# Vector-engine scheduling of the V ones column and of the last feed-forward's normalisation, with a semaphore and line-wrap cleanup

A Trainium2 kernel in raw Bass, reviewed for correctness before it was run.

## The reference

~~~python
import numpy as np
import jax
import jax.numpy as jnp
def _softmax(x, axis=-1):
    return jax.nn.softmax(x, axis=axis)
def _gelu(x):
    return jax.nn.gelu(x, approximate=True)
def _silu(x):
    return jax.nn.silu(x)
def _sigmoid(x):
    return jax.nn.sigmoid(x)
def _layernorm(x, axis=-1, eps=1e-05):
    m = jnp.mean(x, axis=axis, keepdims=True)
    v = jnp.var(x, axis=axis, keepdims=True)
    return (x - m) / jnp.sqrt(v + eps)
def _scatter_add(tgt, idx, src, axis=0):
    return tgt.at[idx].add(src)
def _segment_sum(src, seg, n):
    return jax.ops.segment_sum(src, seg, n)
kernel_name = 'mk_flamingo_gated_d2_seqx_r4_0fda9f'
def setup_inputs(seed: int=0):
    np.random.seed(seed)
    _w = jnp.asarray
    def _rec_inputs():
        import jax
        import jax.numpy as jnp
        _rk = jax.random.key(seed)
        x = 7.22e-05 + 1 * jax.random.normal(jax.random.fold_in(_rk, 1), (16, 256, 256), jnp.float32)
        _lenS = 256 - jax.random.randint(jax.random.fold_in(_rk, 7), (16,), 0, max(1, 256 // 4) + 1, jnp.int32)
        _lenS2 = 77 - jax.random.randint(jax.random.fold_in(_rk, 8), (16,), 0, max(1, 77 // 4) + 1, jnp.int32)
        _ctx_1024P = jax.random.normal(jax.random.fold_in(_rk, 11), (16, 16, 256), jnp.float32)
        _ctx_1024c = jax.random.dirichlet(jax.random.fold_in(_rk, 511), 0.3 * jnp.ones((16,), jnp.float32), (16, 77))
        _ctx_1024t = jnp.einsum('bsk,bkd->bsd', _ctx_1024c, _ctx_1024P)
        _ctx_1024t = _ctx_1024t * jax.lax.rsqrt(jnp.mean(jnp.square(_ctx_1024t)) + 1e-12) * 0.953939
        ctx_1024 = 4.13588e-05 + 0.999923 * (_ctx_1024t + 0.3 * jax.random.normal(jax.random.fold_in(_rk, 611), (16, 77, 256), jnp.float32))
        _validS = jnp.arange(256)[None, :] < _lenS[:, None]
        _validS2 = jnp.arange(77)[None, :] < _lenS2[:, None]
        _causal = jnp.tril(jnp.ones((256, 256), dtype=bool))
        mask_BxS2_bf0 = jnp.logical_not(jnp.ones((16, 77), dtype=bool))
        _g = jax.random.normal(jax.random.fold_in(_rk, 9001), (2, 2), jnp.float32)
        _g = jnp.sign(_g) * jnp.maximum(jnp.abs(_g), 1.0) + (_g == 0) * 1.0
        g_xattn = _g[0]
        g_ffn = _g[1]
        return (x, ctx_1024, mask_BxS2_bf0, g_xattn, g_ffn)
    x, ctx_1024, mask_BxS2_bf0, g_xattn, g_ffn = _rec_inputs()
    def _L0_xattn_setup():
        import jax, jax.numpy as jnp
        import numpy as np
        N_HEADS = 16
        DIM = 256
        HEAD_DIM = DIM // N_HEADS
        def _split_heads(t):
            B, S, _ = t.shape
            return t.reshape(B, S, N_HEADS, HEAD_DIM).transpose(0, 2, 1, 3)
        key = jax.random.key(seed)
        ks = jax.random.split(key, 12)
        B, S = (4, 512)
        scale = 1.0 / np.sqrt(DIM)
        inp = {'x': jax.random.normal(ks[0], (B, S, DIM), jnp.float32), 'memory': jax.random.normal(ks[1], (B, S, DIM), jnp.float32), 'mask': jnp.zeros((B, S), jnp.bool_), 'wq': jax.random.normal(ks[2], (DIM, DIM), jnp.float32) * scale, 'bq': jnp.zeros((DIM,), jnp.float32), 'wk': jax.random.normal(ks[3], (DIM, DIM), jnp.float32) * scale, 'bk': jnp.zeros((DIM,), jnp.float32), 'wv': jax.random.normal(ks[4], (DIM, DIM), jnp.float32) * scale, 'bv': jnp.zeros((DIM,), jnp.float32), 'wo': jax.random.normal(ks[5], (DIM, DIM), jnp.float32) * scale, 'bo': jnp.zeros((DIM,), jnp.float32)}
        return inp
    _L0_xattn_all = _L0_xattn_setup()
    _L0_xattn_in = {k: v for k, v in _L0_xattn_all.items() if k in ('wq', 'bq', 'wk', 'bk', 'wv', 'bv', 'wo', 'bo')}
    del _L0_xattn_all
    def _L0_ffn_setup():
        import jax, jax.numpy as jnp
        import numpy as np
        D = 256
        H = 256
        E = 8
        K = 2
        I = 2 * 256
        ROUTE_SCALE = 1.0
        key = jax.random.key(seed)
        ks = jax.random.split(key, 12)
        s = lambda *sh: 1.0 / np.sqrt(sh[-1])
        return {'x': jax.random.normal(ks[0], (1, 512, D), jnp.float32), 'gate_w': jax.random.normal(ks[1], (E, D), jnp.float32) * s(E, D), 'w1': jax.random.normal(ks[2], (E, H, D), jnp.float32) * s(H, D), 'b1': jax.random.normal(ks[3], (E, H), jnp.float32) * 0.01, 'w2': jax.random.normal(ks[4], (E, D, H), jnp.float32) * s(D, H), 'b2': jax.random.normal(ks[5], (E, D), jnp.float32) * 0.01, 'w3': jax.random.normal(ks[6], (E, H, D), jnp.float32) * s(H, D), 'b3': jax.random.normal(ks[7], (E, H), jnp.float32) * 0.01, 'sw1': jax.random.normal(ks[8], (I, D), jnp.float32) * s(I, D), 'sw2': jax.random.normal(ks[9], (I, D), jnp.float32) * s(I, D), 'sw3': jax.random.normal(ks[10], (D, I), jnp.float32) * s(D, I)}
    _L0_ffn_all = _L0_ffn_setup()
    _L0_ffn_in = {k: v for k, v in _L0_ffn_all.items() if k in ('gate_w', 'w1', 'b1', 'w2', 'b2', 'w3', 'b3', 'sw1', 'sw2', 'sw3')}
    del _L0_ffn_all
    def _L1_xattn_setup():
        import jax, jax.numpy as jnp
        import numpy as np
        EMBED = 256
        HEADS = 16
        HEAD_DIM = EMBED // HEADS
        key = jax.random.key(seed)
        ks = jax.random.split(key, 8)
        B, S = (2, 512)
        return {'values': jax.random.normal(ks[0], (B, S, EMBED), jnp.float32), 'keys': jax.random.normal(ks[1], (B, S, EMBED), jnp.float32), 'query': jax.random.normal(ks[2], (B, S, EMBED), jnp.float32), 'Wv': jax.random.normal(ks[3], (EMBED, EMBED), jnp.float32) * EMBED ** (-0.5), 'Wk': jax.random.normal(ks[4], (EMBED, EMBED), jnp.float32) * EMBED ** (-0.5), 'Wq': jax.random.normal(ks[5], (EMBED, EMBED), jnp.float32) * EMBED ** (-0.5), 'Wo': jax.random.normal(ks[6], (EMBED, EMBED), jnp.float32) * EMBED ** (-0.5), 'bo': jnp.zeros((EMBED,), jnp.float32)}
    _L1_xattn_all = _L1_xattn_setup()
    _L1_xattn_in = {k: v for k, v in _L1_xattn_all.items() if k in ('Wv', 'Wk', 'Wq', 'Wo', 'bo')}
    del _L1_xattn_all
    def _L1_ffn_setup():
        import jax, jax.numpy as jnp
        import numpy as np
        N_EXPERTS = 16
        TOPK = 2
        CAPACITY_FACTOR = 1.0
        EPS_GATE = 1e-06
        LN_EPS = 1e-05
        key = jax.random.key(seed)
        ks = jax.random.split(key, 8)
        B, S, D, F, E = (4, 512, 256, 1024, N_EXPERTS)
        Fp = F // E
        s = 0.02
        return {'x': jax.random.normal(ks[0], (B, S, D), dtype=jnp.float32), 'wg': s * jax.random.normal(ks[1], (D, E), dtype=jnp.float32), 'bg': jnp.zeros((E,), dtype=jnp.float32), 'w1': s * jax.random.normal(ks[2], (E, D, Fp), dtype=jnp.float32), 'b1': jnp.zeros((E, Fp), dtype=jnp.float32), 'w2': s * jax.random.normal(ks[3], (E, Fp, D), dtype=jnp.float32), 'b2': jnp.zeros((E, D), dtype=jnp.float32), 'gamma': jnp.ones((D,), dtype=jnp.float32), 'beta': jnp.zeros((D,), dtype=jnp.float32)}
    _L1_ffn_all = _L1_ffn_setup()
    _L1_ffn_in = {k: v for k, v in _L1_ffn_all.items() if k in ('wg', 'bg', 'w1', 'b1', 'w2', 'b2', 'gamma', 'beta')}
    del _L1_ffn_all
    return {'x': x, 'ctx_1024': ctx_1024, 'mask_BxS2_bf0': mask_BxS2_bf0, 'g_xattn': g_xattn, 'g_ffn': g_ffn, 'L0_xattn_wq': _L0_xattn_in['wq'], 'L0_xattn_bq': _L0_xattn_in['bq'], 'L0_xattn_wk': _L0_xattn_in['wk'], 'L0_xattn_bk': _L0_xattn_in['bk'], 'L0_xattn_wv': _L0_xattn_in['wv'], 'L0_xattn_bv': _L0_xattn_in['bv'], 'L0_xattn_wo': _L0_xattn_in['wo'], 'L0_xattn_bo': _L0_xattn_in['bo'], 'L0_ffn_gate_w': _L0_ffn_in['gate_w'], 'L0_ffn_w1': _L0_ffn_in['w1'], 'L0_ffn_b1': _L0_ffn_in['b1'], 'L0_ffn_w2': _L0_ffn_in['w2'], 'L0_ffn_b2': _L0_ffn_in['b2'], 'L0_ffn_w3': _L0_ffn_in['w3'], 'L0_ffn_b3': _L0_ffn_in['b3'], 'L0_ffn_sw1': _L0_ffn_in['sw1'], 'L0_ffn_sw2': _L0_ffn_in['sw2'], 'L0_ffn_sw3': _L0_ffn_in['sw3'], 'L1_xattn_Wv': _L1_xattn_in['Wv'], 'L1_xattn_Wk': _L1_xattn_in['Wk'], 'L1_xattn_Wq': _L1_xattn_in['Wq'], 'L1_xattn_Wo': _L1_xattn_in['Wo'], 'L1_xattn_bo': _L1_xattn_in['bo'], 'L1_ffn_wg': _L1_ffn_in['wg'], 'L1_ffn_bg': _L1_ffn_in['bg'], 'L1_ffn_w1': _L1_ffn_in['w1'], 'L1_ffn_b1': _L1_ffn_in['b1'], 'L1_ffn_w2': _L1_ffn_in['w2'], 'L1_ffn_b2': _L1_ffn_in['b2'], 'L1_ffn_gamma': _L1_ffn_in['gamma'], 'L1_ffn_beta': _L1_ffn_in['beta']}
def reference(x, ctx_1024, mask_BxS2_bf0, g_xattn, g_ffn, L0_xattn_wq, L0_xattn_bq, L0_xattn_wk, L0_xattn_bk, L0_xattn_wv, L0_xattn_bv, L0_xattn_wo, L0_xattn_bo, L0_ffn_gate_w, L0_ffn_w1, L0_ffn_b1, L0_ffn_w2, L0_ffn_b2, L0_ffn_w3, L0_ffn_b3, L0_ffn_sw1, L0_ffn_sw2, L0_ffn_sw3, L1_xattn_Wv, L1_xattn_Wk, L1_xattn_Wq, L1_xattn_Wo, L1_xattn_bo, L1_ffn_wg, L1_ffn_bg, L1_ffn_w1, L1_ffn_b1, L1_ffn_w2, L1_ffn_b2, L1_ffn_gamma, L1_ffn_beta):
    import jax
    import jax.numpy as jnp
    def _L0_xattn_ref(x, memory, mask, wq, bq, wk, bk, wv, bv, wo, bo):
        import jax, jax.numpy as jnp
        import numpy as np
        N_HEADS = 16
        DIM = 256
        HEAD_DIM = DIM // N_HEADS
        def _split_heads(t):
            B, S, _ = t.shape
            return t.reshape(B, S, N_HEADS, HEAD_DIM).transpose(0, 2, 1, 3)
        B, Sq, _ = x.shape
        q = _split_heads(x @ wq.T + bq) / np.sqrt(HEAD_DIM)
        k = _split_heads(memory @ wk.T + bk)
        v = _split_heads(memory @ wv.T + bv)
        logit = jnp.einsum('bhqd,bhkd->bhqk', q, k)
        m = mask[:, None, None, :]
        logit = jnp.where(m, -jnp.inf, logit)
        weights = jax.nn.softmax(logit, axis=-1)
        out = jnp.einsum('bhqk,bhkd->bhqd', weights, v)
        out = out.transpose(0, 2, 1, 3).reshape(B, Sq, DIM)
        return out @ wo.T + bo
    def _L0_ffn_ref(x, gate_w, w1, b1, w2, b2, w3, b3, sw1, sw2, sw3):
        import jax, jax.numpy as jnp
        import numpy as np
        D = 256
        H = 256
        E = 8
        K = 2
        I = 2 * 256
        ROUTE_SCALE = 1.0
        B, S, _ = x.shape
        xt = x.reshape(-1, D)
        logits = xt @ gate_w.T
        scores = jax.nn.softmax(logits.astype(jnp.float32), axis=-1)
        top_vals, idx = jax.lax.top_k(scores, K)
        weights = jnp.take_along_axis(scores, idx, axis=1).astype(x.dtype) * ROUTE_SCALE
        xs = xt[:, None, :] * weights[:, :, None]
        y = jnp.zeros_like(xt)
        for e in range(E):
            mask = (idx == e).astype(x.dtype)
            h = jax.nn.silu(jnp.einsum('tkd,hd->tkh', xs, w1[e]) + b1[e])
            x2 = jnp.einsum('tkh,dh->tkd', h, w2[e]) + b2[e]
            x3 = jnp.einsum('tkd,hd->tkh', xs, w3[e]) + b3[e]
            y = y + jnp.sum(x2 * x3 * mask[:, :, None], axis=1)
        z = jax.nn.silu(xt @ sw1.T) * (xt @ sw2.T) @ sw3.T
        return (y + z).reshape(B, S, D)
    def _L1_xattn_ref(values, keys, query, Wv, Wk, Wq, Wo, bo):
        import jax, jax.numpy as jnp
        import numpy as np
        EMBED = 256
        HEADS = 16
        HEAD_DIM = EMBED // HEADS
        N, Q, _ = query.shape
        v = (values @ Wv.T).reshape(N, -1, HEADS, HEAD_DIM)
        k = (keys @ Wk.T).reshape(N, -1, HEADS, HEAD_DIM)
        q = (query @ Wq.T).reshape(N, -1, HEADS, HEAD_DIM)
        energy = jnp.einsum('nqhd,nkhd->nhqk', q, k)
        attn = jax.nn.softmax(energy / HEAD_DIM ** 0.5, axis=-1)
        out = jnp.einsum('nhqk,nkhd->nqhd', attn, v).reshape(N, Q, EMBED)
        return out @ Wo.T + bo
    def _L1_ffn_ref(x, wg, bg, w1, b1, w2, b2, gamma, beta):
        import jax, jax.numpy as jnp
        import numpy as np
        N_EXPERTS = 16
        TOPK = 2
        CAPACITY_FACTOR = 1.0
        EPS_GATE = 1e-06
        LN_EPS = 1e-05
        B, S, D = x.shape
        E = wg.shape[1]
        capacity = int(CAPACITY_FACTOR * B)
        scores = jax.nn.softmax(x @ wg + bg, axis=-1)
        _, top_i = jax.lax.top_k(scores, TOPK)
        mask = jax.nn.one_hot(top_i, E, dtype=scores.dtype).sum(-2)
        masked = scores * mask
        denom = masked.sum(0, keepdims=True) + EPS_GATE
        route = masked / denom * capacity
        route_e = jnp.transpose(route, (2, 0, 1))
        max_len = S // 2
        _, seq_ids = jax.lax.top_k(route_e, max_len)
        seq_ids = jnp.sort(seq_ids, axis=-1)
        b_idx = jnp.arange(B)[None, :, None]
        xg = x[b_idx, seq_ids]
        h = jnp.einsum('ebld,edf->eblf', xg, w1) + b1[:, None, None, :]
        h = jax.nn.gelu(h, approximate=False)
        out = jnp.einsum('eblf,efd->ebld', h, w2) + b2[:, None, None, :]
        outs = jnp.zeros_like(x).at[b_idx, seq_ids].add(out)
        z = x + outs
        mu = z.mean(-1, keepdims=True)
        var = ((z - mu) ** 2).mean(-1, keepdims=True)
        return (z - mu) / jnp.sqrt(var + LN_EPS) * gamma + beta
    x = x + jnp.tanh(g_xattn[0]) * _L0_xattn_ref(_layernorm(x, axis=-1), ctx_1024, mask_BxS2_bf0, L0_xattn_wq, L0_xattn_bq, L0_xattn_wk, L0_xattn_bk, L0_xattn_wv, L0_xattn_bv, L0_xattn_wo, L0_xattn_bo)
    x = x + jnp.tanh(g_ffn[0]) * _L0_ffn_ref(_layernorm(x, axis=-1), L0_ffn_gate_w, L0_ffn_w1, L0_ffn_b1, L0_ffn_w2, L0_ffn_b2, L0_ffn_w3, L0_ffn_b3, L0_ffn_sw1, L0_ffn_sw2, L0_ffn_sw3)
    x = x + jnp.tanh(g_xattn[1]) * _L1_xattn_ref(ctx_1024, ctx_1024, _layernorm(x, axis=-1), L1_xattn_Wv, L1_xattn_Wk, L1_xattn_Wq, L1_xattn_Wo, L1_xattn_bo)
    x = x + jnp.tanh(g_ffn[1]) * _L1_ffn_ref(_layernorm(x, axis=-1), L1_ffn_wg, L1_ffn_bg, L1_ffn_w1, L1_ffn_b1, L1_ffn_w2, L1_ffn_b2, L1_ffn_gamma, L1_ffn_beta)
    return x
_drawn_inputs = setup_inputs
def setup_inputs(seed=0):
    import zlib
    import numpy as np
    out = dict(_drawn_inputs(seed))
    spreads = {'g_ffn': (-1.0, 0.2),
     'L0_xattn_bq': (0.0, 0.1),
     'L0_xattn_bk': (0.0, 0.8),
     'L0_xattn_bv': (0.0, 0.1),
     'L0_xattn_bo': (0.0, 0.1),
     'L1_xattn_bo': (0.0, 0.1),
     'L1_ffn_bg': (0.0, 0.1),
     'L1_ffn_b1': (0.0, 0.1),
     'L1_ffn_b2': (0.0, 0.1),
     'L1_ffn_gamma': (1.0, 0.2),
     'L1_ffn_beta': (0.0, 0.1)}
    factors = {'L0_ffn_b1': 6.655, 'L0_ffn_b2': 4.316, 'L0_ffn_b3': 5.388}
    for name, (base, spread) in spreads.items():
        noise = np.random.default_rng([zlib.crc32(name.encode()), seed]).standard_normal(out[name].shape)
        drawn = base * np.exp(spread * noise) if base else spread * noise
        out[name] = jnp.asarray(drawn.astype(out[name].dtype))
    for name, factor in factors.items():
        out[name] = (out[name] * factor).astype(out[name].dtype)
    return out
~~~

## The kernel before

This version passed the check below.

Parts that the change does not touch are left out, as marked.

~~~python
from contextlib import ExitStack
import concourse.bass as bass
from concourse import mybir
ALU = mybir.AluOpType
ACT = mybir.ActivationFunctionType
F32 = mybir.dt.float32
BF16 = mybir.dt.bfloat16
F16 = mybir.dt.float16
F32R = mybir.dt.float32r
U8 = mybir.dt.uint8
AX = mybir.AxisListType
P = 128
B, S, D = 16, 256, 256
SK = 77
H, HD = 16, 16
KC = D // P
NT = B * S // P
TB = S // P
GT = 4
NG = NT // GT
GN = GT * P
HG = 4
# ... lines 23 to 27 left out
KVN = 412
TOP = S // 2
EPS = 1e-5
EPS_GATE = 1e-6
NEG = -1e30
RSTEPS = 17
CST = 2 * P + HG + 2 * E1 + 2 * KC + C1 + 3 * E0 * KC + KC * E0 + KC * E1
BCST = 5 * D + E1 + 4
PARTS = ((1, 0), (0, 1), (0, 0))
def build(nc, a, out):
    ctx = ExitStack()
    with ctx:
        def sb(name, shape, dt=F32):
            return ctx.enter_context(nc.sbuf_tensor(name, shape, dt))
        def sem(name):
            return ctx.enter_context(nc.semaphore(name))
        X = sb("X", [P, NT, D])
        cst = sb("cst", [P, CST])
        o = [0]
        def const(n):
            o[0] += n
            return cst[:, o[0] - n:o[0]]
# ... lines 50 to 89 left out
        def tmp(stack, name, shape, dt=F32):
            return stack.enter_context(nc.sbuf_tensor(name, shape, dt))[(slice(None),) * len(shape)]
        with over() as att:
# ... lines 93 to 116 left out
            PT = tmp(att, "PT", [SK, 4, 2, 4, P], F16)
# ... lines 118 to 137 left out
        with over() as f1:
# ... lines 139 to 151 left out
            smT = tmp(f1, "smT", [E1, NT * P])
            route = tmp(f1, "route", [P, 2, S])
            rden = tmp(f1, "rden", [P, S])
            selb = tmp(f1, "selb", [P, 2, S], BF16)
            selT = smT[:, 0:B * S // 2].bitcast(BF16).rearrange("p (b s) -> p b s", b=B)
            selg = [tmp(f1, f"selg{k}", [E1, GN], BF16) for k in range(2)]
            hgf = tmp(f1, "hgf", [P, 2, GN])
            hmf = tmp(f1, "hmf", [P, 2, GN])
            hm = tmp(f1, "hm", [P, 2, 2, GN], F32R)
            z = tmp(f1, "z", [P, GT, D])
            zs = tmp(f1, "zs", [P, 4, GT])
            zraw = tmp(f1, "zraw", [P, GT, 6])
            zmean = tmp(f1, "zmean", [P, GT])
            zrstd = tmp(f1, "zrstd", [P, GT])
        ps = ctx.enter_context(nc.psum_tensor("ps", [P, 8, 512], F32))
        L = {n: sem("ld_" + n) for n in ("const", "small", "x0", "x1", "kv", "attn0", "shared", "feed0", "attn1", "ctx1", "feed1", "late")}
        Le = [sem(f"ld_expert{e}") for e in range(E0)]
        names = """prep cst tanh stc stat statc wsh wsl csh csl kps kcp kl vps vf vh vl vm vp vc vmk
            xn xnTps xnT xl qps q ql kbd sc mx sub ex ph pl ptps pt pv osum rec on oTps oT ol y res res2 bn
            stg chk fxn fxTps fxT fxf fxl lps rst rex sel0 pTps pTc gA gAs gB gG gGh gGl zps zcp
            pps pb mb ups u hf hh hl x3ps x3 x3m x2ps x23 acc yps0 fres fbn wh wl sh sl rws b2
            lgps lgc rst1 rex1 smps smc rt dps tk sel selT selR selg hps gelu mps hm hmh hml hmr yps z zbn zst zmn
            zpow zn zo out bsp msk""".split()
        s = {n: sem("s_" + n) for n in names}
        def wait(e, key, v):
            if isinstance(v, int) and v <= 0:
                return
            e.wait_ge(s[key], v)
        def tile_of(x, t):
            return x[:, t, :] if isinstance(t, int) else x[:, bass.ds(t, 1), :].rearrange("p a d -> p (a d)")
        def col(x, t):
# ... lines 183 to 191 left out
        def _(sp):
            def ld(key, dst, src):
                sp.dma_start(dst, src).then_inc(L[key], 16)
            ld("attn0", wattn_raw[:, :, 1, :], a["wattn0"])
            ld("kv", ctx_raw[:, 1], a["ctxT"])
# ... lines 197 to 206 left out
            for e in range(E0):
                sp.dma_start(w0_raw[:, e, :, 1, :], a["feed0"][:, e]).then_inc(Le[e], 16)
            wait(sp, "fres", NG)
            ld("attn1", wattn_raw[:, :, 1, :], a["wattn1"])
# ... lines 211 to 224 left out
            for g in range(NG):
                wait(sp, "zo", 2 * (g + 1))
                sp.dma_start(out[:, GT * g:GT * (g + 1), :], X[:, GT * g:GT * (g + 1), :]).then_inc(s["out"], 16)
            wait(sp, "out", 16 * NG)
        @block.gpsimd
        def _(pool):
# ... lines 231 to 236 left out
            pool.wait_ge(s["cst"], 3)
            def split(key, n, hi, lo, src):
                pool.tensor_copy(hi, src).then_inc(s[key], 1)
                wait(pool, key, n + 1)
                pool.tensor_tensor(lo, src, hi, ALU.subtract).then_inc(s[key], 1)
            def attention(l):
                base = NT * l
# ... lines 244 to 279 left out
            rsqrt(2)
            def feed0(g, first=False):
                for e in range(E0):
                    n = g * E0 + e
                    if first and e + 2 < E0:
                        expert_lo(e + 2)
                    for hf in range(2):
# ... lines 287 to 290 left out
                        wait(pool, "x23", 2 * n + hf + 1)
                        pool.tensor_tensor(yT[:, hf, :], yT[:, hf, :], x23[:, hf, :], ALU.add).then_inc(s["acc"], 1)
            def feed0_weights():
                wait(pool, "sh", 1)
# ... lines 295 to 310 left out
            rsqrt(4)
            pool.wait_ge(L["feed1"], 32)
            split("wl", E0, w1f[:, 0, :], w1f[:, 1, :], w1f_raw[:, 1, :])
            split("wl", E0 + 2, w2f[:, 0, :], w2f[:, 1, :], w2f_raw[:, 1, :])
            def feed1(g, k):
                wait(pool, "yps", g + (-1))
                pool.tensor_copy(selg[k], span(selT.rearrange("e b s -> e (b s)"), g * GN, GN)).then_inc(s["selg"], 1)
            def root(g):
                wait(pool, "zst", 5 * g + 5)
                pool.tensor_tensor(zrstd, zs[:, 3, :], mhalf[:, 0:GT], ALU.pow).then_inc(s["zpow"], 1)
            wait(pool, "selT", 16 * (GT // TB))
            feed1(0, 0)
# ... lines 323 to 331 left out
        def _(act):
            act.dma_start(X[:, 0:NT // 2, :], a["x"][:, 0:NT // 2, :]).then_inc(L["x0"], 16)
            act.dma_start(X[:, NT // 2:NT, :], a["x"][:, NT // 2:NT, :]).then_inc(L["x1"], 16)
            act.wait_ge(L["attn0"], 16)
            raw = wattn_raw[:, :, 1, :]
            act.mul(wattn[:, 0, 0, :], raw[:, 0], HD ** -0.5).then_inc(s["wsh"], 1)
            act.copy(wattn[:, 1:4, 0, :], raw[:, 1:4]).then_inc(s["wsh"], 1)
            act.wait_ge(L["kv"], 16)
            act.copy(ctxT[:, 0], ctx_raw[:, 1]).then_inc(s["csh"], 1)
            act.wait_ge(L["const"], 32)
            act.activation(tg[:, :], gates, ACT.Tanh).then_inc(s["tanh"], 1)
            def kv(l):
                if l == 1:
                    act.wait_ge(L["attn1"], 16)
                    act.copy(wattn[:, :, 0, :], wattn_raw[:, :, 1, :]).then_inc(s["wsh"], 1)
                    act.wait_ge(L["ctx1"], 16)
                    act.copy(ctxT[:, 0], ctx_raw[:, 1]).then_inc(s["csh"], 1)
                for oc in range(KC):
                    for n in range(3):
# ... lines 351 to 357 left out
                        else:
                            act.copy(kT[:, 0, oc, lo:hi], src).then_inc(s["kcp"], 1)
                def values_mid(b):
                    wait(act, "vl", B * l + b + 1)
                    act.copy(Vb[:, 1, b, :].rearrange("s (h d) -> s h d", h=H)[:, :, 0:HD],
                             vr[:, b % 2, :].rearrange("s (h d) -> s h d", h=H)).then_inc(s["vm"], 1)
                for b in range(B):
# ... lines 365 to 369 left out
                    else:
                        wait(act, "vps", B * l + b + 1)
                        act.copy(dst, ps[0:SK, 2 + b % 2, 0:D].rearrange("s (h d) -> s h d", h=H)
                                 ).then_inc(s["vh"], 1)
# ... lines 374 to 395 left out
            def oT_copy(v):
                wait(act, "oTps", v + 1)
                act.copy(oT[:, 0], ps[:, 7, 0:D].rearrange("p (k t) -> p k t", k=KC)).then_inc(s["oT"], 1)
            def attention(l):
                base = NT * l
                def values(b, kb):
                    wait(act, "pv", 2 * b + (base - 2) if not isinstance(b, int) or b >= 2 else base)
                    src = Vb[:, :, b, :] if isinstance(b, int) \
                        else Vb[:, :, bass.ds(b, 1), :].rearrange("s k a n -> s k (a n)")
# ... lines 405 to 428 left out
                kv(l)
                wait(act, "vmk", 4 if l == 0 else 7)
                wait(act, "vp", B * (l + 1))
                values(0, 0)
# ... lines 433 to 443 left out
                for t in range(NT - 4, NT + 2):
                    k = t % 4
                    step(t, b=t <= NT, n=t + 1 < NT, x=t < NT, kb=(k // TB + 1) % 2,
                         vb=entry(k, B - 2) if t < NT - 1 else None)
            def xT_copy(v, dst, first_bank=0):
                for kc in range(KC):
                    wait(act, "fxTps", KC * v + (kc + 1))
                    act.copy(dst[:, kc, :], bank(first_bank + kc)).then_inc(s["fxT"], 1)
            def expert_hi(e):
                act.wait_ge(Le[e], 16)
                act.copy(w0[:, e, :, 0, :], w0_raw[:, e, :, 1, :]).then_inc(s["wh"], 1)
            def feed0(g, first=False, last=False):
                wait(act, "rst", RSTEPS * g + 2)
                act.activation(R0["a"][:, :], R0["a"][:, :], ACT.Exp).then_inc(s["rex"], 1)
# ... lines 458 to 493 left out
                if not last:
                    wait(act, "x3ps", 2 * E0 * g + 2 * E0)
                    xT_copy(g + 1, xT[:, 0], 6)
            def feed1(g, last=False):
                for c in range(C1):
                    m = g * C1 + c
# ... lines 500 to 508 left out
            attention(0)
            act.wait_ge(L["shared"], 32)
            act.copy(sw12[:, :, 0, :], sw12_raw[:, :, 1, :]).then_inc(s["sh"], 1)
            xT_copy(0, xT[:, 0], 6)
# ... lines 513 to 539 left out
        def _(v):
            def stats(k):
# ... lines 542 to 553 left out
                v.tensor_scalar(mean[:, :], mean[:, :], 0.5, None, ALU.mult).then_inc(s["bsp"], 1)
                v.tensor_tensor(st[:, 0, :], st[:, 3, :], st[:, 2, :], ALU.add).then_inc(s["bsp"], 1)
                v.wait_ge(s["bsp"], 2 * k)
                v.tensor_scalar(epsm[:, :], st[:, 0, :], 1.0 / D, EPS, ALU.mult, ALU.add).then_inc(s["stat"], 1)
            def context_lo(k):
                wait(v, "csh", k)
# ... lines 560 to 567 left out
            context_lo(1)
            v.wait_ge(L["const"], 32)
            v.wait_ge(L["small"], 16 * 5)
            v.tensor_scalar(mrow[:, :], mrow8, NEG, None, ALU.mult).then_inc(s["prep"], 1)
            v.tensor_scalar(keep[:, :], mcol8[:, :], -1.0, 1.0, ALU.mult, ALU.add).then_inc(s["prep"], 1)
            v.tensor_copy(rw[:, 0, :], gates_raw).then_inc(s["rws"], 1)
            wait(v, "rws", 1)
            v.tensor_tensor(rw[:, 1, :], gates_raw, rw[:, 0, :], ALU.subtract).then_inc(s["rws"], 1)
            v.wait_ge(s["tanh"], 1)
            for r, g in ((1, 0), (2, 1), (3, 3), (4, 3)):
                v.tensor_scalar(rows[:, r, :], rows[:, r, :], tg[:, g:g + 1], None, ALU.mult).then_inc(s["msk"], 1)
            v.tensor_scalar(bqk[:, 0, :], bqk[:, 0, :], HD ** -0.5, None, ALU.mult).then_inc(s["msk"], 1)
            def input_stats(b):
                if b in (0, B // 2):
                    v.wait_ge(L["x0" if b == 0 else "x1"], 16)
                for t in range(b * TB, (b + 1) * TB):
                    v.bn_stats(bnraw[:, t, :], X[:, t, :]).then_inc(s["bn"], 1)
            def kv(l):
                if l == 1:
                    wait(v, "wsh", 3)
                    v.tensor_tensor(wattn[:, :, 1, :], wattn_raw[:, :, 1, :], wattn[:, :, 0, :],
                                    ALU.subtract).then_inc(s["wsl"], 1)
                    context_lo(2)
                for oc in range(KC):
                    for n in range(3):
                        c = oc * 3 + n
                        lo, hi = n * KVN, min(B * SK, (n + 1) * KVN)
                        wait(v, "kcp", 6 * l + c + 1)
                        src = ps[:, c % 2, 0:hi - lo]
                        if l == 0:
                            v.scalar_tensor_tensor(kT[:, 1, oc, lo:hi], src, bqk[:, 1, oc:oc + 1],
                                                   kT[:, 0, oc, lo:hi], ALU.add, ALU.subtract).then_inc(s["kl"], 1)
                        else:
                            v.tensor_tensor(kT[:, 1, oc, lo:hi], src, kT[:, 0, oc, lo:hi], ALU.subtract
                                            ).then_inc(s["kl"], 1)
                def heads(x):
                    return x.rearrange("s (h d) -> s h d", h=H)
                def values_lo(b):
                    hi, lo = heads(Vb[:, 0, b, :])[:, :, 0:HD], heads(vr[:, b % 2, :])
                    wait(v, "vh", B * l + b + 1)
                    if b >= 2 or l == 1:
                        wait(v, "vp", B * l + b - 1)
                    if l == 0:
                        v.scalar_tensor_tensor(lo, heads(vf[:, b % 2, :]), keep[:, b:b + 1], hi, ALU.mult, ALU.subtract
                                               ).then_inc(s["vl"], 1)
                    else:
                        v.tensor_tensor(lo, heads(ps[0:SK, 2 + b % 2, 0:D]), hi, ALU.subtract).then_inc(s["vl"], 1)
                for b in range(B):
                    if l == 0:
                        wait(v, "vps", b + 1)
                        wait(v, "vl", b - 1)
                        v.tensor_tensor(vf[:, b % 2, :], ps[0:SK, 2 + b % 2, 0:D], rows[0:SK, 0, :], ALU.add
                                        ).then_inc(s["vf"], 1)
                        input_stats(b)
                        if b:
                            values_lo(b - 1)
                    else:
                        values_lo(b)
                if l == 0:
                    values_lo(B - 1)
                for k in range(3):
                    v.memset(Vb[:, k, :, :].rearrange("s b (h d) -> s b h d", h=H)[:, :, :, HD], float(k == 0)
                             ).then_inc(s["vmk"], 1)
                if l == 0:
                    wait(v, "vmk", 3)
                    ones = Vb[:, 0, :, :].rearrange("s b (h d) -> s b h d", h=H)[:, :, :, HD]
                    v.tensor_tensor(ones, ones, keep[:, :].unsqueeze(2).to_broadcast([SK, B, H]), ALU.mult
                                    ).then_inc(s["vmk"], 1)
            def attention(l):
                base = NT * l
                def norm(t, k):
                    wait(v, "xnTps", t + (base - 1))
                    v.tensor_scalar(xn_a[:, k % 2, :], tile_of(X, t), col(mean, t), col(rstd, t),
                                    ALU.subtract, ALU.mult).then_inc(s["xn"], 1)
                def keys(b, kb):
                    kd = Kbd[kb].rearrange("p l c (j s) -> p l c j s", j=HG)
                    for j in range(HG):
                        i = v.tensor_scalar(kd[:, :, :, j, :], span(kT, b * SK, SK), headm[:, j:j + 1],
                                            None, ALU.mult)
                    i.then_inc(s["kbd"], 1)
                def top(t, j):
                    wait(v, "sc", t + (base + 1))
                    sc = ps[:, 2 * j:2 * j + 2, 0:HG * SK].rearrange("p g (h s) -> p g h s", h=HG)
                    v.tensor_reduce(nmx[:, 8 * j:8 * j + 8].rearrange("p (g h) -> p g h", g=2), sc, AX.X, ALU.max
                                    ).then_inc(s["mx"], 1)
                def less(t, j):
# ... lines 654 to 657 left out
                    v.tensor_tensor(Pf[:, 8 * j:8 * j + 8, :].rearrange("p (g h) s -> p g h s", g=2), sc,
                                    mx.to_broadcast([P, 2, HG, SK]), ALU.subtract).then_inc(s["sub"], 1)
                def out_sum(t, j):
                    wait(v, "pv", t + (base + 1))
# ... lines 662 to 664 left out
                    v.tensor_reduce(o_s[:, hs, :],
                                    ps[:, 5 if j == 0 else 7, 0:24 * V1].rearrange("p (h k d) -> p h d k", h=8, k=3),
                                    AX.X, ALU.add).then_inc(s["osum"], 1)
                def out_norm(t):
                    wait(v, "osum", 2 * t + (2 * base + 2))
                    v.reciprocal(rec, o_s[:, :, HD]).then_inc(s["rec"], 1)
                    wait(v, "rec", t + (base + 1))
                    v.tensor_tensor(o_a.rearrange("p (h d) -> p h d", h=H), o_s[:, :, 0:HD],
                                    rec.unsqueeze(2).to_broadcast([P, H, HD]), ALU.mult).then_inc(s["on"], 1)
                def o_lo(t):
                    wait(v, "oT", t + (base + 1))
                    v.tensor_tensor(oT[:, 1], ps[:, 7, 0:D].rearrange("p (k t) -> p k t", k=KC), oT[:, 0],
                                    ALU.subtract).then_inc(s["ol"], 1)
# ... lines 678 to 692 left out
                def residual(t):
                    wait(v, "y", t + (base + 1))
                    v.scalar_tensor_tensor(tile_of(X, t), ps[:, 7, 0:D], tg[:, l:l + 1], tile_of(X, t),
                                           ALU.mult, ALU.add).then_inc(s["res"], 1)
                def moments(t):
                    wait(v, "res2", t + (base + 1))
# ... lines 699 to 748 left out
            def group_norm(g, done, dst):
# ... lines 750 to 754 left out
                i.then_inc(s["fxn"], 1)
            def group_lo(n, dst=xT, first_bank=0):
                for kc in range(KC):
                    wait(v, "fxT", n + (kc + 1))
                    v.tensor_tensor(dst[:, 1, kc, :], bank(first_bank + kc), dst[:, 0, kc, :], ALU.subtract
                                    ).then_inc(s["fxl"], 1)
            def choose(R, T, E, src, bias, pr, code, sem_step, sem_exp, c0, x0, out_sel,
                       between=None):
                def sh(x):
# ... lines 764 to 778 left out
                link(v.tensor_tensor(ra, src, bcast(0), ALU.subtract))
                v.wait_ge(s[sem_exp], x0)
                link(v.tensor_reduce(rm[:, 1, 0:T], ra, AX.X, ALU.add))
                link(v.reciprocal(rm[:, 2, 0:T], rm[:, 1, 0:T]))
# ... lines 783 to 797 left out
                return c
            def feed0(g, next_norm=None, first=False):
                def gated(ic):
                    if ic == 0:
# ... lines 802 to 836 left out
                for e in range(E0):
# ... lines 838 to 848 left out
                    for oc in range(KC):
                        wait(v, "x3ps", 2 * n + oc + 1)
                        wait(v, "x23", 2 * n - 1 + oc) if not (isinstance(g, int) and g == 0 and e == 0) else None
                        v.tensor_tensor(x3[:, oc, :], bank(2 + oc), pb[:, e % 2, :], ALU.mult).then_inc(s["x3"], 1)
                        wait(v, "hh", 2 * n + oc + 1)
# ... lines 854 to 858 left out
                    for oc in range(KC):
                        wait(v, "x3", 2 * n + oc + 1)
                        v.scalar_tensor_tensor(x3[:, oc, :], x3[:, oc, :], b23c[:, 1, e, oc:oc + 1], mb,
                                               ALU.add, ALU.mult).then_inc(s["x3m"], 1)
                    for oc in range(KC):
                        wait(v, "x2ps", 2 * n + oc + 1)
                        wait(v, "acc", 2 * n - 1 + oc) if not (isinstance(g, int) and g == 0 and e == 0) else None
                        wait(v, "x3m", 2 * n + oc + 1)
                        v.scalar_tensor_tensor(x23[:, oc, :], bank(4 + oc), b23c[:, 0, e, oc:oc + 1], x3[:, oc, :],
                                               ALU.add, ALU.mult).then_inc(s["x23"], 1)
                    if e == E0 - 5 and next_norm is not None:
                        group_norm(next_norm, next_norm, xn4)
            def residual0(g):
                wait(v, "yps0", g + 1)
                xg = group_of(X, g)
                v.scalar_tensor_tensor(xg, ps[:, 4:6, :].rearrange("p b (t d) -> p (b t) d", t=2), tg[:, 2:3], xg,
                                       ALU.mult, ALU.add).then_inc(s["fres"], 1)
            def group_stats(g):
                wait(v, "fres", g + 1)
# ... lines 878 to 920 left out
            wait(v, "dps", 1)
            v.tensor_scalar(rden, ps[:, 6, 0:S], EPS_GATE, None, ALU.add).then_inc(s["tk"], 1)
            wait(v, "tk", 1)
            v.reciprocal(rden, rden).then_inc(s["tk"], 1)
# ... lines 925 to 935 left out
                for j in range(2):
                    v.match_replace(route[:, j, :], top8[:, j, :], route[:, j, :], -1.0).then_inc(s["tk"], 1)
                n += 2
            wait(v, "tk", n)
            v.tensor_scalar(selb, route, 0.0, None, ALU.is_lt).then_inc(s["sel"], 1)
            v.wait_ge(L["late"], 32)
            v.tensor_copy(b2s[:, 0, :], b2f).then_inc(s["b2"], 1)
            v.wait_ge(s["b2"], 1)
            v.tensor_tensor(b2r[:, 0, :], b2f, b2s[:, 0, :], ALU.subtract).then_inc(s["b2"], 1)
            v.wait_ge(s["b2"], 2)
            v.tensor_copy(b2s[:, 1, :], b2r[:, 0, :]).then_inc(s["b2"], 1)
            v.wait_ge(s["b2"], 3)
            v.tensor_tensor(b2r[:, 1, :], b2r[:, 0, :], b2s[:, 1, :], ALU.subtract).then_inc(s["b2"], 1)
            v.wait_ge(s["b2"], 4)
            v.tensor_copy(b2s[:, 2, :], b2r[:, 1, :]).then_inc(s["b2"], 1)
            def finish(g):
                xg = group_of(X, g)
                v.tensor_tensor(xg, xg, rows[:, 4, :].unsqueeze(1).to_broadcast([P, GT, D]), ALU.add
                                ).then_inc(s["zo"], 1)
                wait(v, "zpow", g + 1)
                wait(v, "zmn", 2 * g + 2)
                for k in range(GT):
                    i = v.tensor_scalar(z[:, k, :], z[:, k, :], zmean[:, k:k + 1], zrstd[:, k:k + 1],
                                        ALU.subtract, ALU.mult)
                i.then_inc(s["zn"], 1)
                wait(v, "zn", 2 * g + 1)
                v.tensor_tensor(z, z, rows[:, 3, :].unsqueeze(1).to_broadcast([P, GT, D]), ALU.mult
                                ).then_inc(s["zn"], 1)
                wait(v, "zn", 2 * g + 2)
                wait(v, "zo", 2 * g + 1)
                v.tensor_tensor(xg, xg, z, ALU.add).then_inc(s["zo"], 1)
            def feed1(g, buf, first=False, last=False):
                for c in range(C1):
                    if c == 2 and not first:
                        finish(g + (-1))
                    if c == 4 and not last:
                        group_norm(g + 1, g + (2 * NG), (xn4, xn4b)[1 - buf])
                    m = g * C1 + c
                    wait(v, "gelu", m + 1)
                    wait(v, "mps", m + 1)
                    wait(v, "hml", m - 1)
                    v.tensor_tensor(hmf[:, c % 2, :], hgf[:, c % 2, :], bank(2 + c % 2), ALU.mult
                                    ).then_inc(s["hm"], 1)
                    wait(v, "hmh", m + 1)
                    v.tensor_tensor(hm[:, c % 2, 1, :], hmf[:, c % 2, :], hm[:, c % 2, 0, :],
                                    ALU.subtract).then_inc(s["hml"], 1)
                if not last:
                    group_lo(KC * g + (2 * KC * NG + KC))
                wait(v, "yps", g + 1)
                v.tensor_tensor(z, (xn4, xn4b)[buf], ps[:, 4:8, 0:D], ALU.add).then_inc(s["z"], 1)
                wait(v, "z", g + 1)
                for k in range(GT):
# ... lines 988 to 997 left out
                link(v.scalar_tensor_tensor(zs[:, 0, :], zs[:, 1, :], D / 4.0, zs[:, 2, :], ALU.mult, ALU.add), 4)
                v.tensor_tensor(zs[:, 1, :], me, mo, ALU.add).then_inc(s["zmn"], 1)
                link(v.tensor_scalar(zs[:, 3, :], zs[:, 0, :], 1.0 / D, EPS, ALU.mult, ALU.add), 5)
                wait(v, "zmn", 2 * g + 1)
                v.tensor_scalar(zmean, zs[:, 1, :], 0.5, None, ALU.mult).then_inc(s["zmn"], 1)
            feed1(0, 0, first=True)
            with v.Fori(0, NG // 2 - 1) as pair:
# ... lines 1005 to 1009 left out
        def _(pe):
            def product(dst, terms, mid=False):
                n = 0
                for wpart, xpart in terms:
# ... lines 1014 to 1025 left out
            def kv(l):
                wait(pe, "csl", l + 1)
                for oc in range(KC):
                    for n in range(3):
                        c = oc * 3 + n
                        lo, hi = n * KVN, min(B * SK, (n + 1) * KVN)
                        if c >= 2:
                            wait(pe, "kl", 6 * l + c - 1)
                        product(ps[:, c % 2, 0:hi - lo],
                                [(lambda i, kc=kc: wa(1, i, kc, oc),
                                  lambda j, kc=kc: ctxT[:, j, kc, lo:hi]) for kc in range(KC)]).then_inc(s["kps"], 1)
                for b in range(B):
                    if b >= 2:
                        if l == 0:
                            wait(pe, "vf", b - 1)
                        else:
                            wait(pe, "vl", B * l + b - 1)
                    product(ps[0:SK, 2 + b % 2, 0:D],
                            [(lambda i, kc=kc: ctxT[:, i, kc, b * SK:(b + 1) * SK],
                              lambda j, kc=kc: wattn[:, 2, j, kc * D:(kc + 1) * D]) for kc in range(KC)]).then_inc(s["vps"], 1)
            def attention(l):
                base = NT * l
                def turn(t, k):
                    wait(pe, "xn", t + (base + 1))
                    wait(pe, "ql", t + base)
                    for kc in range(KC):
                        i = pe.transpose(ps[:, 6, kc * P:(kc + 1) * P], xn_a[:, k % 2, kc * P:(kc + 1) * P], ident)
                    i.then_inc(s["xnTps"], 1)
                def query(t):
                    wait(pe, "xl", t + (base + 1))
                    for oc in range(KC):
                        i = product(ps[:, 6, D + oc * P:D + (oc + 1) * P],
                                    [(lambda i, kc=kc: wa(0, i, kc, oc),
                                      lambda j, kc=kc: xnT_a[:, j, kc, :]) for kc in range(KC)])
                    i.then_inc(s["qps"], 1)
# ... lines 1061 to 1089 left out
                    for hh in range(H):
                        o, vc = (hh % 8) * 3 * V1, Vc[(k // TB) % 2]
                        bk = 7 if hh < 8 else 5
                        pe.matmul(ps[:, bk, o:o + 3 * V1], PT[:, hh // 4, 0, hh % 4, :],
                                  vc[:, hh].rearrange("s k d -> s (k d)"), start=True, stop=False)
                        i = pe.matmul(ps[:, bk, o:o + 2 * V1], PT[:, hh // 4, 1, hh % 4, :],
                                      vc[:, hh, 0:2].rearrange("s k d -> s (k d)"), start=False, stop=True)
                    i.then_inc(s["pv"], 1)
                def turn_out(t):
                    wait(pe, "on", t + (base + 1))
                    for kc in range(KC):
                        i = pe.transpose(ps[:, 7, kc * P:(kc + 1) * P], o_a[:, kc * P:(kc + 1) * P], ident)
                    i.then_inc(s["oTps"], 1)
                def project(t):
                    wait(pe, "ol", t + (base + 1))
                    product(ps[:, 7, 0:D], [(lambda i, kc=kc: oT[:, i, kc, :], lambda j, kc=kc: wattn[:, 3, j, kc * D:(kc + 1) * D])
                                            for kc in range(KC)]).then_inc(s["y"], 1)
                kv(l)
                wait(pe, "vmk", 4 if l == 0 else 7)
                wait(pe, "vp", B * (l + 1))
                wait(pe, "vl", B * (l + 1))
                wait(pe, "kl", 6 * (l + 1))
                turn(0, 0)
                query(0)
                def step(t, k, b, bp, n=True, c=True, x=True, w=True):
                    if n:
                        turn(t + 1, k + 1)
                    if x:
                        scores(t, k, b)
                    if c:
                        weigh(t + (-2), (k + 2) % 4, bp)
# ... lines 1121 to 1129 left out
                    if w:
                        turn_probs(t + (-1), k + 1, 3)
                    if c:
                        project(t + (-2))
                for k in range(4):
                    step(k, k, k // TB, (k - 2) // TB, w=k >= 1, c=k >= 2)
                with pe.Fori(2, (NT - 4) // TB, 2) as b0:
                    for k in range(4):
                        step(b0 * TB + k, k, b0 + k // TB, b0 + (k - 2) // TB)
                for t in range(NT - 4, NT + 2):
                    step(t, t % 4, t // TB, (t - 2) // TB, n=t + 1 < NT, x=t < NT, w=t <= NT)
            def turn_group(n, src, first_bank):
                wait(pe, "fxn", n + 1)
                for kc in range(KC):
                    for k in range(GT):
                        i = pe.transpose(ps[:, first_bank + kc, k * P:(k + 1) * P], src[:, k, kc * P:(kc + 1) * P], ident)
                    i.then_inc(s["fxTps"], 1)
            def logits(bk, w, E, x):
                for k in range(GT):
                    i = product(ps[:, bk, k * E:(k + 1) * E],
                                [(lambda i, kc=kc: x[:, i, kc, k * P:(k + 1) * P], lambda j, kc=kc: w[:, j, kc, :])
                                 for kc in range(KC)])
                return i
            def sum_back(g):
                wait(pe, "acc", 2 * E0 * g + 2 * E0)
                wait(pe, "x23", 2 * E0 * g + 2 * E0)
                for k in range(GT):
                    for oc in range(KC):
                        i = pe.transpose(ps[:, 4 + k // 2, (k % 2) * D + oc * P:(k % 2) * D + (oc + 1) * P],
                                         yT[:, oc, k * P:(k + 1) * P], ident)
                i.then_inc(s["yps0"], 1)
            def feed0(g, first=False, last=False):
                wait(pe, "u", 2 * E0 * g)
                wait(pe, "fxl", KC * g + KC)
# ... lines 1164 to 1269 left out
            wait(pe, "b2", 5)
            pe.wait_ge(L["late"], 32)
            wait(pe, "tk", 1)
            def feed1(g, buf, last=False):
                wait(pe, "fxl", KC * g + (2 * KC * NG + KC))
                wait(pe, "selg", g + 1)
                def hidden(c, m):
                    wait(pe, "gelu", m - 1)
                    product(bank(c % 2), [(lambda i, kc=kc: cols(w1f[:, i, :], kc, c, E1 * F1),
                                           lambda j, kc=kc: xT[:, j, kc, :]) for kc in range(KC)]
                            ).then_inc(s["hps"], 1)
                    wait(pe, "hm", m - 1)
                    pe.matmul(bank(2 + c % 2), selh[:, c, :], selg[buf], start=True, stop=True).then_inc(s["mps"], 1)
                def down(c, m):
                    wait(pe, "hml", m + 1)
                    if c == 0:
                        wait(pe, "z", g)
                    for k in range(GT):
                        for i, j in PARTS:
                            r = pe.matmul(ps[:, 4 + k, 0:D], hm[:, c % 2, i, k * P:(k + 1) * P],
                                          w2f[:, j, c * D:(c + 1) * D], start=(c == 0 and (i, j) == PARTS[0]), stop=False)
                    r.then_inc(s["hmr"], 1)
                hidden(0, g * C1)
                hidden(1, g * C1 + 1)
                for c in range(C1):
                    if c + 2 < C1:
                        hidden(c + 2, g * C1 + (c + 2))
                    if c == C1 - 2 and not last:
                        wait(pe, "gelu", g * C1 + C1)
                        turn_group(g + (2 * NG + 1), (xn4, xn4b)[1 - buf], 0)
                    down(c, g * C1 + c)
                for k in range(GT):
                    for j in range(3):
                        i = pe.matmul(ps[:, 4 + k, 0:D], selg[buf][:, k * P:(k + 1) * P], b2s[:, j, :],
                                      start=False, stop=(j == 2))
                i.then_inc(s["yps"], 1)
# ... lines 1306 to 1310 left out
def kernel(**inputs):
# ... lines 1312 to 1353 left out
    arrays["selp"] = np.repeat(np.tile(np.eye(E0, dtype=f), (3, 1)), P, axis=1).astype(bf).reshape(3 * E0, E0, P)
# ... lines 1355 to 1358 left out
    for k, x in arrays.items():
        x = np.ascontiguousarray(x)
        ins[f"in_{k}"] = x
        aps[k] = nc.dram_tensor(f"in_{k}", x.shape, mybir.dt.from_np(x.dtype), kind="ExternalInput").ap()
    out = nc.dram_tensor("out_0", (P, NT, D), F32, kind="ExternalOutput").ap()
# ... lines 1364 to 1367 left out
~~~

## The change

The change smooths the Vector engine's work in two places. In `kv`, the ones column of `Vb` and its mask are written before the value loop, off the tail that attention waits for. In the second feed-forward, the four steps of `finish` for the previous group are spread over chunks 2 to 5, and the next group's `group_norm` moves to chunk 6, so the matmul pipeline no longer stalls behind one long Vector burst. The unused load semaphore `feed0` goes and long lines are wrapped.

~~~diff
--- before.py
+++ after.py
@@ -163,9 +163,10 @@
             zraw = tmp(f1, "zraw", [P, GT, 6])
             zmean = tmp(f1, "zmean", [P, GT])
             zrstd = tmp(f1, "zrstd", [P, GT])
         ps = ctx.enter_context(nc.psum_tensor("ps", [P, 8, 512], F32))
-        L = {n: sem("ld_" + n) for n in ("const", "small", "x0", "x1", "kv", "attn0", "shared", "feed0", "attn1", "ctx1", "feed1", "late")}
+        L = {n: sem("ld_" + n) for n in ("const", "small", "x0", "x1", "kv", "attn0", "shared", "attn1", "ctx1",
+                                         "feed1", "late")}
         Le = [sem(f"ld_expert{e}") for e in range(E0)]
         names = """prep cst tanh stc stat statc wsh wsl csh csl kps kcp kl vps vf vh vl vm vp vc vmk
             xn xnTps xnT xl qps q ql kbd sc mx sub ex ph pl ptps pt pv osum rec on oTps oT ol y res res2 bn
             stg chk fxn fxTps fxT fxf fxl lps rst rex sel0 pTps pTc gA gAs gB gG gGh gGl zps zcp
@@ -599,8 +600,16 @@
                                                    kT[:, 0, oc, lo:hi], ALU.add, ALU.subtract).then_inc(s["kl"], 1)
                         else:
                             v.tensor_tensor(kT[:, 1, oc, lo:hi], src, kT[:, 0, oc, lo:hi], ALU.subtract
                                             ).then_inc(s["kl"], 1)
+                for k in range(3):
+                    v.memset(Vb[:, k, :, :].rearrange("s b (h d) -> s b h d", h=H)[:, :, :, HD], float(k == 0)
+                             ).then_inc(s["vmk"], 1)
+                if l == 0:
+                    wait(v, "vmk", 3)
+                    ones = Vb[:, 0, :, :].rearrange("s b (h d) -> s b h d", h=H)[:, :, :, HD]
+                    v.tensor_tensor(ones, ones, keep[:, :].unsqueeze(2).to_broadcast([SK, B, H]), ALU.mult
+                                    ).then_inc(s["vmk"], 1)
                 def heads(x):
                     return x.rearrange("s (h d) -> s h d", h=H)
                 def values_lo(b):
                     hi, lo = heads(Vb[:, 0, b, :])[:, :, 0:HD], heads(vr[:, b % 2, :])
@@ -624,16 +633,8 @@
                     else:
                         values_lo(b)
                 if l == 0:
                     values_lo(B - 1)
-                for k in range(3):
-                    v.memset(Vb[:, k, :, :].rearrange("s b (h d) -> s b h d", h=H)[:, :, :, HD], float(k == 0)
-                             ).then_inc(s["vmk"], 1)
-                if l == 0:
-                    wait(v, "vmk", 3)
-                    ones = Vb[:, 0, :, :].rearrange("s b (h d) -> s b h d", h=H)[:, :, :, HD]
-                    v.tensor_tensor(ones, ones, keep[:, :].unsqueeze(2).to_broadcast([SK, B, H]), ALU.mult
-                                    ).then_inc(s["vmk"], 1)
             def attention(l):
                 base = NT * l
                 def norm(t, k):
                     wait(v, "xnTps", t + (base - 1))
@@ -947,29 +948,33 @@
             v.wait_ge(s["b2"], 3)
             v.tensor_tensor(b2r[:, 1, :], b2r[:, 0, :], b2s[:, 1, :], ALU.subtract).then_inc(s["b2"], 1)
             v.wait_ge(s["b2"], 4)
             v.tensor_copy(b2s[:, 2, :], b2r[:, 1, :]).then_inc(s["b2"], 1)
-            def finish(g):
+            def finish(g, steps=range(4)):
                 xg = group_of(X, g)
-                v.tensor_tensor(xg, xg, rows[:, 4, :].unsqueeze(1).to_broadcast([P, GT, D]), ALU.add
-                                ).then_inc(s["zo"], 1)
-                wait(v, "zpow", g + 1)
-                wait(v, "zmn", 2 * g + 2)
-                for k in range(GT):
-                    i = v.tensor_scalar(z[:, k, :], z[:, k, :], zmean[:, k:k + 1], zrstd[:, k:k + 1],
-                                        ALU.subtract, ALU.mult)
-                i.then_inc(s["zn"], 1)
-                wait(v, "zn", 2 * g + 1)
-                v.tensor_tensor(z, z, rows[:, 3, :].unsqueeze(1).to_broadcast([P, GT, D]), ALU.mult
-                                ).then_inc(s["zn"], 1)
-                wait(v, "zn", 2 * g + 2)
-                wait(v, "zo", 2 * g + 1)
-                v.tensor_tensor(xg, xg, z, ALU.add).then_inc(s["zo"], 1)
+                if 0 in steps:
+                    v.tensor_tensor(xg, xg, rows[:, 4, :].unsqueeze(1).to_broadcast([P, GT, D]), ALU.add
+                                    ).then_inc(s["zo"], 1)
+                if 1 in steps:
+                    wait(v, "zpow", g + 1)
+                    wait(v, "zmn", 2 * g + 2)
+                    for k in range(GT):
+                        i = v.tensor_scalar(z[:, k, :], z[:, k, :], zmean[:, k:k + 1], zrstd[:, k:k + 1],
+                                            ALU.subtract, ALU.mult)
+                    i.then_inc(s["zn"], 1)
+                if 2 in steps:
+                    wait(v, "zn", 2 * g + 1)
+                    v.tensor_tensor(z, z, rows[:, 3, :].unsqueeze(1).to_broadcast([P, GT, D]), ALU.mult
+                                    ).then_inc(s["zn"], 1)
+                if 3 in steps:
+                    wait(v, "zn", 2 * g + 2)
+                    wait(v, "zo", 2 * g + 1)
+                    v.tensor_tensor(xg, xg, z, ALU.add).then_inc(s["zo"], 1)
             def feed1(g, buf, first=False, last=False):
                 for c in range(C1):
-                    if c == 2 and not first:
-                        finish(g + (-1))
-                    if c == 4 and not last:
+                    if 2 <= c < 6 and not first:
+                        finish(g + (-1), (c - 2,))
+                    if c == 6 and not last:
                         group_norm(g + 1, g + (2 * NG), (xn4, xn4b)[1 - buf])
                     m = g * C1 + c
                     wait(v, "gelu", m + 1)
                     wait(v, "mps", m + 1)
@@ -1041,9 +1046,10 @@
                         else:
                             wait(pe, "vl", B * l + b - 1)
                     product(ps[0:SK, 2 + b % 2, 0:D],
                             [(lambda i, kc=kc: ctxT[:, i, kc, b * SK:(b + 1) * SK],
-                              lambda j, kc=kc: wattn[:, 2, j, kc * D:(kc + 1) * D]) for kc in range(KC)]).then_inc(s["vps"], 1)
+                              lambda j, kc=kc: wattn[:, 2, j, kc * D:(kc + 1) * D]) for kc in range(KC)]
+                            ).then_inc(s["vps"], 1)
             def attention(l):
                 base = NT * l
                 def turn(t, k):
                     wait(pe, "xn", t + (base + 1))
@@ -1101,9 +1107,10 @@
                         i = pe.transpose(ps[:, 7, kc * P:(kc + 1) * P], o_a[:, kc * P:(kc + 1) * P], ident)
                     i.then_inc(s["oTps"], 1)
                 def project(t):
                     wait(pe, "ol", t + (base + 1))
-                    product(ps[:, 7, 0:D], [(lambda i, kc=kc: oT[:, i, kc, :], lambda j, kc=kc: wattn[:, 3, j, kc * D:(kc + 1) * D])
+                    product(ps[:, 7, 0:D], [(lambda i, kc=kc: oT[:, i, kc, :],
+                                             lambda j, kc=kc: wattn[:, 3, j, kc * D:(kc + 1) * D])
                                             for kc in range(KC)]).then_inc(s["y"], 1)
                 kv(l)
                 wait(pe, "vmk", 4 if l == 0 else 7)
                 wait(pe, "vp", B * (l + 1))
@@ -1141,9 +1148,10 @@
             def turn_group(n, src, first_bank):
                 wait(pe, "fxn", n + 1)
                 for kc in range(KC):
                     for k in range(GT):
-                        i = pe.transpose(ps[:, first_bank + kc, k * P:(k + 1) * P], src[:, k, kc * P:(kc + 1) * P], ident)
+                        i = pe.transpose(ps[:, first_bank + kc, k * P:(k + 1) * P],
+                                         src[:, k, kc * P:(kc + 1) * P], ident)
                     i.then_inc(s["fxTps"], 1)
             def logits(bk, w, E, x):
                 for k in range(GT):
                     i = product(ps[:, bk, k * E:(k + 1) * E],
@@ -1286,9 +1294,10 @@
                         wait(pe, "z", g)
                     for k in range(GT):
                         for i, j in PARTS:
                             r = pe.matmul(ps[:, 4 + k, 0:D], hm[:, c % 2, i, k * P:(k + 1) * P],
-                                          w2f[:, j, c * D:(c + 1) * D], start=(c == 0 and (i, j) == PARTS[0]), stop=False)
+                                          w2f[:, j, c * D:(c + 1) * D], start=(c == 0 and (i, j) == PARTS[0]),
+                                          stop=False)
                     r.then_inc(s["hmr"], 1)
                 hidden(0, g * C1)
                 hidden(1, g * C1 + 1)
                 for c in range(C1):
~~~

## The check

The check is the build for the chip, then a run in the instruction-level simulator with its race detector on. The run must end, and the outputs must be finite and agree with the reference within bounds. The ways it can end:

A. it passes
B. a data race: two accesses to the same memory (SBUF, PSUM or DRAM) that nothing orders, a PSUM bank conflict among them
C. a semaphore race: a wait that different increments can meet, or an increment or clear that is not ordered with a wait and can change what the wait sees
D. deadlock or hang: instructions wait on each other for ever, whether the build finds the cycle, the simulator stops, or the run times out
E. NaN or inf turns up in an output or on the way
F. wrong values: finite, but they differ from the reference by more than the check allows
G. a read of memory that was never written or still holds another tile's data, or an access out of bounds
H. the build refuses the kernel: no space, an operand or instruction that the hardware rules do not allow, or a check of the builder such as low-precision accumulation
I. the chip stops the program with an error

## The review, before the run

**Ones column of `Vb`, layer 0.** The three memsets and the multiply by `keep` now precede `values_lo`.
- `keep` comes from an early Vector `tensor_scalar`. Both `wait(v, "rws", 1)` and `wait(v, "vmk", 3)` are met by later Vector instructions, so the read of `keep` is ordered without help from `vh`.
- Act and Pool also fill `Vb`. The visible value writes cover `[:, :, 0:HD]`, while the memsets touch element `HD` only, so the bytes are disjoint.
- The earlier version already ran these memsets unordered with `values_mid(B - 1)`, which starts on the same `vl` increment, and it passed.

**Lost meaning of `vmk`.** It used to mark the end of Vector's `kv` work and no longer does.
- Act also waits `wait(act, "vp", B * (l + 1))`. By the names, `vp` follows `vm`, and `vm` follows `vl`, so all `values_lo` and `vf` work is still covered.
- PE waits for all of `vl` and `kl` itself before it reuses banks 0 to 3.
- Counts are unchanged: 3 + 1 = 4 for layer 0, then 7 for layer 1.
- `wait(v, "vmk", 3)` also drained the last `bn_stats` before the statistics. The body of `stats` is partly hidden. `bn` is incremented by every `bn_stats` of `input_stats`, and its likely consumer is a wait there.

**Ones column, layer 1.** `Vb` appears to share memory with the first feed-forward, so those accesses must be over before the memsets.
- The memsets follow the `kl` loop, whose last wait is `kcp` 12. That follows `kps` 12, which follows every PE instruction of `feed0`, including `sum_back(NG - 1)`.
- `sum_back` waits for all of `acc`, so Pool's `yT` and `x23` accesses are ordered too.
- Act's `feed0` work precedes its `kcp` copies in program order.

**Split `finish`.** `C1` is 16 · 64 / 128 = 8, so steps 0 to 3 land at c = 2, 3, 4, 5 and `group_norm` at c = 6. All exist in every trip.
- `zo` and `zn` still rise by two per group, in order. Step 3 still waits for `zn` 2g+2 and `zo` 2g+1. The SP wait `2 * (g + 1)` is met only after the final add.
- `z`, `zmean` and `zrstd` are single buffers. Their next overwrite follows the eighth chunk, or in Pool's `root(g)` after `zst` 5g+5. Both come after c = 5.
- The final `finish`, with its default `range(4)`, runs all four steps.

**Deadlock around the later `group_norm`.** PE at c = 6 waits for `gelu` 8g+8 and then for `fxn`.
- Vector emits `fxn` at the top of its c = 6, needing only chunks 0 to 5. Those need `down` no later than c = 3 under the usual two-buffer `hmr` wait.
- The eighth `gelu` may sit behind `hmh` of c = 6 on Act. That needs `hm` of c = 6, whose inputs `gelu` 7 and `mps` 7 come from `hidden(6)`, issued by PE at c = 4.
- That `hmh` needs `down(4)`, also already issued. Nothing needs `down(6)`, so there is no cycle.

**Buffers of `group_norm`.** The destination is the other of `xn4` and `xn4b`. Its last Vector reader was the previous group's `z` add. Its last PE reader was that group's transposes, covered by the `done` argument. It reads X of group g+1, which `finish(g - 1)` does not touch.

**PSUM.** Banks 0 and 1 are transposed into only after `gelu` 8g+8. Banks 2 to 7 keep their old waits.

**Semaphore `feed0`.** The expert loads use `Le[e]`, and no visible line uses `L["feed0"]`. A hidden use would fail with a missing key.

**Numerics.** The operations and operands are the same; only their order in the stream differs.

The place that deserves the least trust is the moved `vmk` block: it removes a late Vector drain, and part of the following `stats` code is not visible.

Chances: A 92%, B 3%, C 0.5%, D 2%, E 0.3%, F 0.7%, G 0.3%, H 1%, I 0.2%.

Forecast: A

## The result

The version passed the check.

## Which parts matter

Each of these was run through the same check:

- the change without its part at lines 603 to 603 (from `def heads(x):`) of the kernel before: deadlocked ("DeadlockException: Deadlock detected! / simulate(): machine quiescent with 29 timeline(s) still parked — deadlock: /   core 0 I-187: parked on SemWait { wait: SyncWait { sync_type: semaphore, id: 151, ant_name: Some("s_ex"), wait_mode: sem_ge_imm, wait_value: Some(1), wait_reg: None }, receive_overhead_ns: 35 }")
- the change without its part at lines 628 to 971 (from `for k in range(3):`) of the kernel before: failed with a data race ("RaceCondition: Single-core race (core 0) / READ(Vb) without proper synchronization with prior op WRITE(Vb) which is DVE instruction #87, but this READ is only synchronized with DVE instructions through #82. / Prior Instruction I-2667 : DVE Memset out=[dt.bfloat16@Vb_set+16:[[13056, 77], [17, 256]]] mode=Const constant=16256  update:S[s_vmk]++1")
- the change without its part at lines 1145 to 1290 (from `i = pe.transpose(ps[:, first_bank + kc, k * P:(k + 1) * P], src[:, k, `) of the kernel before: passed the check

## Why

**Moved ones column, counts.** The version passed, and two runs with a part left out show what the move rests on. In the code shown, `vmk` is raised only by the three memsets and by the layer-0 multiply with `keep`. That gives 3 + 1 = 4, then 4 + 3 = 7, which matches `wait(pe, "vmk", 4 if l == 0 else 7)` and the same wait on Act.

**No block at all.** Without the early insertion, the diff still deletes the late block, so no `vmk` increment remains.
- In code order, PE finishes `kv(0)` and then stands at its `vmk` wait, ahead of `turn(0, 0)`. Act stands at its own `vmk` wait, ahead of `values(0, 0)`.
- Vector runs past the place where the block stood without raising `vmk`, so neither wait can be met.
- The message names a wait for `s_ex` at 1. That reads as a consequence: attention never starts, so no `ex` increment comes. The message does not say which engine that waiter is on.

**Two blocks.** With lines 628 to 971 left as before, the early and late blocks both exist.
- `vmk` reaches 4 from the early block, so the late block's own `wait(v, "vmk", 3)` is already met when Vector comes to it, and the readers' waits at 4 no longer order them behind the late block either.
- The run reports a race on `Vb` with a Vector memset of constant 16256, which is bf16 1.0, at offset 16 with step 17. That is the `k == 0` memset of element `HD`.
- The number #87 fits the late block of layer 0. Visible Vector instructions before it are 15 up to `kl`, 4 in the early block and 64 in the value loop, 83 in all, plus any from left-out lines. The early block's first memset would be only the 16th visible one.
- The message does not name the reader, but "through #82" fits the late multiply by `keep`, which reads what the late memset wrote. Counting back from #87, #86 and #85 are `values_lo(15)` and `values_lo(14)`, #84 and #83 are the last two `bn_stats`, and #82 is the last `vf`, which Vector would know of through its wait for `vh` 16 (the Act wait behind that is in left-out lines). A reader behind `vl` 16 would be ordered through #86.

So in the new version `vmk` reports the ones column and says nothing of the value loop. The block moved whole: within a layer, no Vector write to that column follows the increment that releases the readers.

**Value writes.** `values_lo` and `values_mid` now come after the memsets. Their visible accesses to `Vb` (a read in `values_lo`, a write in `values_mid`) cover `[:, :, 0:HD]` while the memsets touch `HD`, so no byte is shared. Readers of the values are held by the `vp` waits. The increments of `vp` are in left-out lines, so that chain is supported by the clean race detector rather than by code shown.

**Split `finish`.** E1 · F1 = 1024 hidden columns in chunks of 128 give C1 = 8, so `2 <= c < 6` reaches all four steps in every trip that is not the first. Each wait stays with its step: `zpow` and `zmn` with step 1, `zn` 2g+1 with step 2, `zn` 2g+2 and `zo` 2g+1 with step 3.
- `zo` still rises by two per group, and the store waits for `2 * (g + 1)`.
- `z` is next overwritten after the chunk loop, behind `wait(v, "yps", g + 1)`, and all four steps precede that in Vector's order.
- An upper bound of 5 would drop the last add of every group but the final one and leave `zo` short; by the counts, the final `finish` and the later stores would then park, while early stores could pass on a later group's increments (not run).

**`group_norm` at c = 6.** PE calls `turn_group` at `c == C1 - 2`, which is 6, before `down(6)`. Vector emits `fxn` at the top of its own c = 6, before that chunk's `hm`. At that point Vector needs only chunks 0 to 5. Moving the norm to c = 7 would let Vector finish chunk 6 first; whether that still ends was not run.

**What the runs do not settle.** The split of `finish` was never removed alone: its run also restored the late memsets and failed on those. Only the full pass and the passing run with lines 1145 to 1290 as before cover it. Lines 1145 to 1290 left as before passed, as expected of re-wrapped lines. Removal of `L["feed0"]` was not isolated; the successful build shows that nothing needed it.

## On a chip

In layer 1 the early memsets may write element `HD` of `Vb` while Act writes the neighbouring 2-byte elements. The bytes are disjoint by the code, but nothing shown measures two engines writing neighbouring halves of one SBUF word at the same time. Whether the new order saves time on a chip is also open; nothing shown measures it.

## The review in hindsight

The review forecast A and was right. The step that decided it was "Lost meaning of `vmk`": it asked what the semaphore had covered beyond the ones column and found `vl`, `kl` and `vp` waits for the rest. The run with both blocks present shows that a `vmk` count reached by the early block does not cover later Vector writes to that column.

The counts 4 and 7 were also worked out, and the run without the early block shows how much they matter. The `vp` to `vm` to `vl` chain was taken "by the names", which the review said openly; the lines that raise `vp` are left out and the pass agrees. The deadlock walk for `group_norm` at c = 6 placed PE and Vector in order and held.

## What to carry to other kernels

When a block that raises a semaphore moves earlier, list everything its waiters relied on and find another wait for each item that now comes after it. Move the block whole: here, leaving it out deadlocked, and leaving the old copy in place raced, because the early copy already satisfied the wait. When one burst is split over loop trips, check that every step's trip exists and that each wait moves with its step.
